# Tanh recurrence and top-two expert feed-forward, with layer norms and residuals

A Trainium2 kernel in raw Bass, and a series of changes to it. Each change is traced through the code, then its result is given.

The kernel gives each engine its own instruction stream and orders the streams only with semaphores, which count such things as groups, time steps or tiles. It first normalises the tokens, projects them, runs a tanh recurrence between the vector and scalar engines, and splits the transposed expert weights into high and low halves in SBUF. It then routes each token to two experts: GpSimd scatters rows into `x_sorted`, and `tiles` records the row offset and the expert of each of `MT` listed tiles. The tile loop loads 128 rows on the sync queue, transposes them, runs the gate, up and down products on the tensor engine with evacuation by the scalar and vector engines, and stores to `y_listed`. Most working buffers have two slots, each reused only after a wait that covers its earlier reader, and a last loop gathers, weights, normalises and adds the residual.

## The inputs

The reference program's inputs, by name, type and shape:

~~~text
L0_attn_x: float32 [32, 256, 128]
L0_attn_A: float32 [128]
L0_attn_B_w: float32 [128, 128]
L0_attn_Wo: float32 [128, 128]
L0_attn_bo: float32 [128]
L0_ffn_gate_w: float32 [8, 128]
L0_ffn_wg: float32 [8, 512, 128]
L0_ffn_wu: float32 [8, 512, 128]
L0_ffn_wd: float32 [8, 128, 512]
~~~

## The kernel

This version passes the check below.

~~~python
from contextlib import ExitStack
import concourse.bass as bass
from concourse import mybir
F32 = mybir.dt.float32
F32R = mybir.dt.float32r
BF16 = mybir.dt.bfloat16
I32 = mybir.dt.int32
U32 = mybir.dt.uint32
ALU = mybir.AluOpType
ACT = mybir.ActivationFunctionType
AX = mybir.AxisListType
P = 128
EPS = 1e-5
def wait_for(eng, sem, value):
    if isinstance(value, int) and value <= 0:
        return
    eng.wait_ge(sem, value)
def wait_apart(eng, settled, sem, value):
    if not isinstance(value, int):
        eng.lower_val(value)
    eng.wait_ge(settled, 1)
    eng.wait_ge(sem, value)
def in_pairs(eng, lo, hi, step):
    if lo == 0:
        step(0, 0)
        step(1, 1)
        lo = 2
    if lo < hi:
        with eng.Fori(lo // 2, hi // 2) as i:
            step(2 * i, 0)
            step(2 * i + 1, 1)
def build(nc, x, A, B_w, Wo, bo, gate_w, wg, wu, wd, out):
    NB, S, D = x.shape
    E, I, _ = wg.shape
    TPT = P // NB
    NT = S // TPT
    GT = 4
    NG = NT // GT
    NCH = 4
    GPC = NG // NCH
    IC = I // P
    NTOK = NT * P
    CAP = NTOK + P
    MT = 2 * NTOK // P + E
    SPARE = E * CAP
    ROWS = SPARE + E * P
    assert D == P and NB * TPT == P and NG % 2 == 0 and MT % 2 == 0 and I == GT * P
    x_sorted = nc.dram_tensor("x_sorted", [ROWS, D], F32, kind="Internal").ap()
    y_listed = nc.dram_tensor("y_listed", [MT * P, D], F32, kind="Internal").ap()
    ctx = ExitStack()
    with ctx:
        def sb(name, shape, dt=F32):
            return ctx.enter_context(nc.sbuf_tensor(name, shape, dt))
        def sem(name):
            return ctx.enter_context(nc.semaphore(name))
        ps = ctx.enter_context(nc.psum_tensor("ps", [P, 8, 512], F32))
        X = sb("X", [P, NT, D])
        H = sb("H", [P, NT, P])
        wg_hi, wg_lo = sb("wg_hi", [P, E * I], F32R), sb("wg_lo", [P, E * I], F32R)
        wu_hi, wu_lo = sb("wu_hi", [P, E * I], F32R), sb("wu_lo", [P, E * I], F32R)
        wd_hi, wd_lo = sb("wd_hi", [P, E * I], F32R), sb("wd_lo", [P, E * I], F32R)
        ident = sb("ident", [P, P])
        below = sb("below", [P, P], BF16)
        ones_bf = sb("ones_bf", [P, P], BF16)
        ones_f = sb("ones_f", [P, P])
        below_f = sb("below_f", [E, E])
        half = sb("half", [P, GT])
        expert_id = sb("expert_id", [P, GT, E])
        expert_row = sb("expert_row", [P, GT, E])
        tile_no = sb("tile_no", [E, MT])
        ecol = sb("ecol", [E, 2])
        tail_row = sb("tail_row", [P, E])
        decay = sb("decay", [P, 1])
        a_col = sb("a_col", [P, 1])
        bo_row = sb("bo_row", [1, D])
        BwT, WoT = sb("BwT", [P, P]), sb("WoT", [P, P])
        gateT = sb("gateT", [P, E])
        small_w = sb("small_w", [P, 2, P])
        gate_in = sb("gate_in", [E, P])
        wstage = sb("wstage", [P, 2, 512])
        xT = sb("xT", [P, 2, 512])
        tmp = sb("tmp", [P, 2, 512])
        xh2 = sb("xh2", [P, 2, 512])
        hid = sb("hid", [P, 2, 512])
        hT_hi, hT_lo = sb("hT_hi", [P, 2, 512], F32R), sb("hT_lo", [P, 2, 512], F32R)
        xeT_hi, xeT_lo = sb("xeT_hi", [P, 2, P], F32R), sb("xeT_lo", [P, 2, P], F32R)
        y_out = sb("y_out", [P, 2, D])
        u_step = ps[:, 7, :]
        st = sb("st", [P, 2, GT, 6])
        mv = sb("mv", [P, 2, GT, 2])
        ve = sb("ve", [P, 2, GT])
        rs = sb("rs", [P, 2, GT])
        nmr = sb("nmr", [P, 2, GT])
        st2 = sb("st2", [P, 2, GT, 6])
        mv2 = sb("mv2", [P, 2, GT, 2])
        ve2 = sb("ve2", [P, 2, GT])
        rs2 = sb("rs2", [P, 2, GT])
        lg = sb("lg", [P, 2, GT, E])
        mx = sb("mx", [P, 2, GT, 8])
        mi = sb("mi", [P, 2, GT, 8], U32)
        oh = sb("oh", [P, 2, 2, GT, E])
        mem = sb("mem", [P, 2, GT, E], BF16)
        gsum = sb("gsum", [P, 2, E])
        msum = sb("msum", [P, 2, E], BF16)
        rank = sb("rank", [P, 2, GT, E])
        sel = sb("sel", [P, 2, 2, GT, E])
        pos = sb("pos", [P, 2, NT], I32)
        pos_w = sb("pos_w", [P, 2, 2, GT], I32)
        margin = sb("margin", [P, NT])
        th = sb("th", [P, NT])
        prob = sb("prob", [P, 2, NT])
        tail = sb("tail", [P, E], I32)
        cnt = sb("cnt", [E, 8])
        cnt_i = sb("cnt_i", [E, 2], I32)
        tb = sb("tb", [E, 4, MT])
        tiles = sb("tiles", [1, 2, MT], I32)
        tail_i = sb("tail_i", [P, E], I32)
        shift = sb("shift", [P, E])
        pos_f, pos_y, pos_t = sb("pos_f", [P, 2 * NT]), sb("pos_y", [P, 2 * NT]), sb("pos_t", [P, 2 * NT])
        zero = sb("zero", [P, D])
        x_in = [sem(f"x_in{c}") for c in range(NCH)]
        small_in, w_in0, w_in1 = sem("small_in"), sem("w_in0"), sem("w_in1")
        w_in = (w_in0, w_in1)
        pool_k, const_ok = sem("pool_k"), sem("const_ok")
        prep_t, prep_c = sem("prep_t"), sem("prep_c")
        w_t, w_hi_ok, w_lo_ok = sem("w_t"), sem("w_hi_ok"), sem("w_lo_ok")
        ln1_st, ln1_mv, ln1_ve, ln1_rs, ln1_x = (sem("ln1_" + n) for n in ("st", "mv", "ve", "rs", "x"))
        ln1_t, ln1_xT, bx_mm, bx_ok = sem("ln1_t"), sem("ln1_xT"), sem("bx_mm"), sem("bx_ok")
        u_ok, h_ok = sem("u_ok"), sem("h_ok")
        hs_ok, o_mm, o_st, o_mv, o_ve, o_rs, o_nm, o_n, x1_ok = (
            sem("o_" + n) for n in ("hs", "mm", "st", "mv", "ve", "rs", "nm", "n", "x1"))
        l2_st, l2_mv, l2_ve, l2_rs, l2_x, l2_t, l2_xT = (
            sem("l2_" + n) for n in ("st", "mv", "ve", "rs", "x", "t", "xT"))
        lg_mm, lg_ok, mx_ok, mi_ok, oh_ok, mem_ok, gs_ok, ms_ok = (
            sem(n) for n in ("lg_mm", "lg_ok", "mx_ok", "mi_ok", "oh_ok", "mem_ok", "gs_ok", "ms_ok"))
        rk_mm, rk_ok, sel_ok, pos_ok = (sem(n) for n in ("rk_mm", "rk_ok", "sel_ok", "pos_ok"))
        pos_kept, pos_back = sem("pos_kept"), sem("pos_back")
        scat = [sem("scat0"), sem("scat1")]
        yp, tl, ypos_ok = sem("yp"), sem("tl"), sem("ypos_ok")
        fill_ok = sem("fill_ok")
        c_mm, c_ok, t_ok = sem("c_mm"), sem("c_ok"), sem("t_ok")
        tiles_mm, tiles_ok, tail_ok, tailed = sem("tiles_mm"), sem("tiles_ok"), sem("tail_ok"), sem("tailed")
        xe_in = [sem("xe_in0"), sem("xe_in1")]
        xe_t, xe_hi, xe_lo = sem("xe_t"), sem("xe_hi"), sem("xe_lo")
        gu_mm, silu_ok, hid_ok, hT_t, hT_hi_ok, hT_lo_ok = (
            sem(n) for n in ("gu_mm", "silu_ok", "hid_ok", "hT_t", "hT_hi_ok", "hT_lo_ok"))
        y_mm, y_ok = sem("y_mm"), sem("y_ok")
        y_st = [sem("y_st0"), sem("y_st1")]
        th_ok, pr_ok = sem("th_ok"), sem("pr_ok")
        gath = [sem("gath0"), sem("gath1")]
        f_a, f_b, f_st, f_mv, f_ve, f_rs, f_n, f_ok = (
            sem("f_" + n) for n in ("a", "b", "st", "mv", "ve", "rs", "n", "ok"))
        out_ok = [sem("out_ok0"), sem("out_ok1")]
        NW = 3 * E
        def tiles4(buf, u):
            return buf[:, u, :].rearrange("p (k d) -> p k d", k=GT)
        block = ctx.enter_context(nc.Block())
        @block.sync
        def _(sp):
            for c in range(NCH):
                for s in range(TPT):
                    sp.dma_start(X[s * NB:(s + 1) * NB, c * (NT // NCH):(c + 1) * (NT // NCH), :],
                                 x[:, c * (S // NCH) + s:(c + 1) * (S // NCH):TPT, :]).then_inc(x_in[c], 16)
                if c == 0:
                    sp.dma_start(small_w[:, 0, :], B_w).then_inc(small_in, 16)
                    sp.dma_start(small_w[:, 1, :], Wo).then_inc(small_in, 16)
                    sp.dma_start(gate_in[:], gate_w).then_inc(small_in, 16)
                    sp.dma_start(bo_row[:], bo.rearrange("(a d) -> a d", a=1)).then_inc(small_in, 16)
                    sp.dma_start(a_col[:], A.rearrange("(d a) -> d a", a=1)).then_inc(small_in, 16)
            for which, w in enumerate((wg, wu, wd)):
                def load(e, u, which=which, w=w):
                    n = which * E + e
                    wait_for(sp, w_t, n - 1)
                    if which < 2:
                        src = w[bass.ds(e, 1), :, :].rearrange("a (k p) d -> p (a k) d", p=P)
                    else:
                        src = w[bass.ds(e, 1), :, :].rearrange("a d (k i) -> d (a k) i", i=P)
                    sp.dma_start(tiles4(wstage, u), src).then_inc(w_in[u], 16)
                if which == 0:
                    load(0, 0)
                    load(1, 1)
                with sp.Fori(1 if which == 0 else 0, E // 2) as i:
                    load(2 * i, 0)
                    load(2 * i + 1, 1)
            sp.wait_ge(tiles_ok, 1)
            sp.wait_ge(tailed, 16 * E)
            sp.wait_ge(fill_ok, 16 * E)
            for u in range(2):
                sp.wait_ge(scat[u], 16 * 2 * GT * NG // 2)
            def rows_of(n):
                return sp.value_load(tiles[0:1, 0, bass.ds(n, 1)], min_val=0, max_val=ROWS - P)
            def load_rows(n, u):
                wait_for(sp, xe_t, n - 1)
                sp.dma_start(wstage[:, u, 0:D], x_sorted[bass.ds(rows_of(n), P), :]).then_inc(xe_in[u], 16)
            def store_rows(n, u):
                sp.wait_ge(y_ok, n + 1)
                sp.dma_start(y_listed[bass.ds(n * P, P), :], y_out[:, u, :]).then_inc(y_st[u], 16)
            load_rows(0, 0)
            load_rows(1, 1)
            with sp.Fori(1, MT // 2) as i:
                for u in range(2):
                    load_rows(2 * i + u, u)
                    store_rows(2 * i + u - 2, u)
            store_rows(MT - 2, 0)
            store_rows(MT - 1, 1)
            def store_out(g, u):
                sp.wait_ge(f_ok, g + 1)
                for s in range(TPT):
                    dst = out.rearrange("b (g t s) d -> g s b t d", t=GT, s=TPT)
                    sp.dma_start(dst[bass.ds(g, 1), s].rearrange("a b t d -> (a b) t d"),
                                 tiles4(tmp, u)[s * NB:(s + 1) * NB]).then_inc(out_ok[u], 16)
            in_pairs(sp, 0, NG, store_out)
            for u in range(2):
                sp.wait_ge(out_ok[u], 16 * TPT * NG // 2)
        @block.gpsimd
        def _(pool):
            pool.memset(ident[:], 0.0).then_inc(pool_k, 1)
            pool.memset(below[:], 0.0).then_inc(pool_k, 1)
            pool.memset(below_f[:], 0.0).then_inc(pool_k, 1)
            pool.memset(ones_bf[:], 1.0).then_inc(const_ok, 1)
            pool.memset(ones_f[:], 1.0).then_inc(const_ok, 1)
            pool.memset(half[:], -0.5).then_inc(const_ok, 1)
            pool.memset(zero[:], 0.0).then_inc(const_ok, 1)
            pool.memset(msum[:], 0.0).then_inc(const_ok, 1)
            pool.wait_ge(pool_k, 3)
            pool.affine_select(out=ident[:], in_=ident[:], compare_op=ALU.not_equal, fill=1.0, base=0,
                               pattern=[[-1, P]], channel_multiplier=1).then_inc(const_ok, 1)
            pool.affine_select(out=below[:], in_=below[:], compare_op=ALU.is_ge, fill=1.0, base=0,
                               pattern=[[-1, P]], channel_multiplier=1).then_inc(const_ok, 1)
            pool.affine_select(out=below_f[:], in_=below_f[:], compare_op=ALU.is_ge, fill=1.0, base=0,
                               pattern=[[-1, E]], channel_multiplier=1).then_inc(const_ok, 1)
            iota = dict(allow_small_or_imprecise_dtypes=True)
            pool.iota(expert_id[:], [[0, GT], [1, E]], base=0, channel_multiplier=0, **iota).then_inc(const_ok, 1)
            pool.iota(expert_row[:], [[0, GT], [CAP, E]], base=0, channel_multiplier=0, **iota).then_inc(const_ok, 1)
            pool.iota(tile_no[:], [[1, MT]], base=0, channel_multiplier=0, **iota).then_inc(const_ok, 1)
            pool.iota(ecol[:, 0:1], [[0, 1]], base=0, channel_multiplier=1, **iota).then_inc(const_ok, 1)
            pool.iota(ecol[:, 1:2], [[0, 1]], base=0, channel_multiplier=CAP, **iota).then_inc(const_ok, 1)
            pool.iota(tail_row[:], [[CAP, E]], base=0, channel_multiplier=1, **iota).then_inc(const_ok, 1)
            pool.wait_ge(const_ok, 14)
            for k in range(E):
                pool.dma_start(x_sorted[SPARE + k * P:SPARE + (k + 1) * P, :], zero[:]).then_inc(fill_ok, 16)
            def power(ve_, rs_, ready, done):
                def step(g, u):
                    pool.wait_ge(ready, g + 1)
                    pool.tensor_tensor(rs_[:, u, :], ve_[:, u, :], half[:], ALU.pow).then_inc(done, 1)
                return step
            in_pairs(pool, 0, NG, power(ve, rs, ln1_ve, ln1_rs))
            def route(g, u):
                pool.wait_ge(o_ve, g + 1)
                pool.tensor_tensor(rs[:, u, :], ve[:, u, :], half[:], ALU.pow).then_inc(o_rs, 1)
                pool.wait_ge(o_n, GT * g + GT)
                pool.tensor_tensor(X[:, bass.ds(GT * g, GT), :], X[:, bass.ds(GT * g, GT), :],
                                   tiles4(tmp, u), ALU.add).then_inc(x1_ok, 1)
                pool.wait_ge(l2_ve, g + 1)
                pool.tensor_tensor(rs2[:, u, :], ve2[:, u, :], half[:], ALU.pow).then_inc(l2_rs, 1)
                pool.wait_ge(pos_ok, g + 1)
                pool.tensor_copy(pos[:, :, bass.ds(GT * g, GT)], pos_w[:, u, :, :]).then_inc(pos_kept, 1)
                for k in range(GT):
                    for c in range(2):
                        pool.indirect_dma_start(
                            out=x_sorted, out_offset=bass.IndirectOffsetOnAxis(
                                ap=pos_w[:, u, c, k:k + 1], axis=0),
                            in_=xh2[:, u, k * P:(k + 1) * P], in_offset=None,
                            bounds_check=ROWS - 1, oob_is_err=False).then_inc(scat[u], 16)
            in_pairs(pool, 0, NG, route)
            pool.wait_ge(tail_ok, 1)
            for e in range(E):
                pool.indirect_dma_start(
                    out=x_sorted, out_offset=bass.IndirectOffsetOnAxis(ap=tail[:, e:e + 1], axis=0),
                    in_=zero[:], in_offset=None, bounds_check=ROWS - 1, oob_is_err=False).then_inc(tailed, 16)
            for u in range(2):
                pool.wait_ge(y_st[u], 16 * MT // 2)
                pool.wait_ge(scat[u], 16 * 2 * GT * NG // 2)
            pool.wait_ge(ypos_ok, 1)
            def gather(g, u):
                wait_for(pool, f_b, GT * (g - 1))
                if not isinstance(g, int):
                    pool.wait_ge(gath[u], 8 * 2 * GT * (g - u))
                pool.tensor_copy(pos_w[:, u, :, :], pos[:, :, bass.ds(GT * g, GT)]).then_inc(pos_back, 1)
                wait_apart(pool, const_ok, pos_back, g + 1)
                for k in range(GT):
                    for c, buf in enumerate((xh2, hid)):
                        pool.indirect_dma_start(
                            out=buf[:, u, k * P:(k + 1) * P], out_offset=None, in_=y_listed,
                            in_offset=bass.IndirectOffsetOnAxis(
                                ap=pos_w[:, u, c, k:k + 1], axis=0),
                            bounds_check=MT * P - 1, oob_is_err=False).then_inc(gath[u], 16)
                pool.wait_ge(f_ve, g + 1)
                pool.tensor_tensor(rs[:, u, :], ve[:, u, :], half[:], ALU.pow).then_inc(f_rs, 1)
            in_pairs(pool, 0, NG, gather)
        @block.tensor
        def _(pe):
            pe.wait_ge(const_ok, 14)
            pe.wait_ge(small_in, 16 * 5)
            pe.transpose(ps[:, 0, 0:P], small_w[:, 0, :], ident[:])
            pe.transpose(ps[:, 0, P:2 * P], small_w[:, 1, :], ident[:])
            pe.transpose(ps[:, 0, 2 * P:2 * P + E], gate_in[:], ident[0:E, 0:E]).then_inc(prep_t, 1)
            pe.wait_ge(prep_c, 4)
            def bx_group(g, u):
                pe.wait_ge(ln1_x, GT * g + GT)
                wait_for(pe, ln1_xT, g - 1)
                for k in range(GT):
                    last = pe.transpose(ps[:, u, k * P:(k + 1) * P], xT[:, u, k * P:(k + 1) * P], ident[:])
                last.then_inc(ln1_t, 1)
                pe.wait_ge(ln1_xT, g + 1)
                wait_for(pe, bx_ok, g - 1)
                pe.matmul(ps[:, 2 + u, :], BwT[:], tmp[:, u, :], start=True, stop=True).then_inc(bx_mm, 1)
            in_pairs(pe, 0, NG, bx_group)
            def weight(n, u, i):
                pe.wait_ge(w_in[u], 16 * i + 16)
                wait_for(pe, w_lo_ok, n - 1)
                for k in range(IC):
                    last = pe.transpose(ps[:, 4 + u, k * P:(k + 1) * P], wstage[:, u, k * P:(k + 1) * P], ident[:])
                last.then_inc(w_t, 1)
            weight(0, 0, 0)
            weight(1, 1, 0)
            with pe.Fori(1, NW // 2) as i:
                weight(2 * i, 0, i)
                weight(2 * i + 1, 1, i)
            def attend(g, u):
                pe.wait_ge(hs_ok, g + 1)
                wait_for(pe, o_n, GT * (g - 1))
                pe.matmul(tiles4(ps, 4 + u), ones_f[0:1, :],
                          bo_row[:].rearrange("a (k d) -> a k d", k=1).broadcast_to([1, GT, D]),
                          start=True, stop=False)
                for k in range(GT):
                    last = pe.matmul(ps[:, 4 + u, k * P:(k + 1) * P], hid[:, u, k * P:(k + 1) * P], WoT[:],
                                     start=False, stop=k == GT - 1)
                last.then_inc(o_mm, 1)
                pe.wait_ge(l2_x, GT * g + GT)
                wait_for(pe, l2_xT, g - 1)
                for k in range(GT):
                    last = pe.transpose(ps[:, u, k * P:(k + 1) * P], xh2[:, u, k * P:(k + 1) * P], ident[:])
                last.then_inc(l2_t, 1)
                pe.wait_ge(l2_xT, g + 1)
                wait_for(pe, lg_ok, g - 1)
                for k in range(GT):
                    last = pe.matmul(ps[:, 2 + u, k * E:(k + 1) * E], xT[:, u, k * P:(k + 1) * P], gateT[:],
                                     start=True, stop=True)
                last.then_inc(lg_mm, 1)
                pe.wait_ge(mem_ok, g + 1)
                wait_for(pe, ms_ok, g)
                wait_for(pe, rk_ok, g - 1)
                rk = ps[:, 6 + u, 0:GT * E].rearrange("p (k e) -> p k e", k=GT)
                pe.matmul(rk, below[:], mem[:, u, :, :], start=True, stop=False)
                pe.matmul(rk, ones_bf[:], msum[:, (1 - u):(2 - u), :].broadcast_to([P, GT, E]),
                          start=False, stop=False)
                for k in range(GT - 1):
                    last = pe.matmul(rk[:, k + 1:GT, :], ones_bf[:],
                                     mem[:, u, k:k + 1, :].broadcast_to([P, GT - 1 - k, E]),
                                     start=False, stop=k == GT - 2)
                last.then_inc(rk_mm, 1)
            in_pairs(pe, 0, NG, attend)
            pe.wait_ge(ms_ok, NG)
            pe.wait_ge(rk_ok, NG)
            pe.matmul(ps[0:E, 0, 0:1], msum[:, 1, :], ones_bf[:, 0:1], start=True, stop=True)
            pe.matmul(ps[:, 0, E:2 * E], ones_bf[:], msum[:, 1, :], start=True, stop=True).then_inc(c_mm, 1)
            pe.wait_ge(c_ok, 1)
            pe.matmul(ps[0:E, 1, 0:1], below_f[:], cnt[:, 1:2], start=True, stop=True)
            pe.matmul(ps[0:E, 1, 1:2], ones_f[0:E, 0:E], cnt[:, 1:2], start=True, stop=True).then_inc(c_mm, 1)
            pe.wait_ge(t_ok, 1)
            pe.matmul(ps[0:1, 2, 0:MT], ones_f[0:E, 0:1], tb[:, 2, :], start=True, stop=True)
            pe.matmul(ps[0:1, 3, 0:MT], ones_f[0:E, 0:1], tb[:, 3, :], start=True, stop=True).then_inc(tiles_mm, 1)
            pe.wait_ge(tiles_ok, 1)
            pe.wait_ge(w_lo_ok, NW)
            pe.wait_ge(w_hi_ok, NW)
            def t_x(n, u, i):
                pe.wait_ge(xe_in[u], 16 * i + 16)
                wait_for(pe, xe_hi, n)
                wait_for(pe, xe_lo, n)
                pe.transpose(ps[:, 6, 0:P], wstage[:, u, 0:P], ident[:]).then_inc(xe_t, 1)
            def gate_up(n, u):
                pe.wait_ge(xe_hi, n + 1)
                pe.wait_ge(xe_lo, n + 1)
                wait_for(pe, hid_ok, n - 1)
                e = pe.value_load(tiles[0:1, 1, bass.ds(n, 1)], min_val=0, max_val=E - 1)
                for b, hi, lo in ((0, wg_hi, wg_lo), (2, wu_hi, wu_lo)):
                    acc = ps[:, b + u, :]
                    pe.matmul(acc, xeT_hi[:, u, :], hi[:, bass.ds(e * I, I)], start=True, stop=False)
                    pe.matmul(acc, xeT_hi[:, u, :], lo[:, bass.ds(e * I, I)], start=False, stop=False)
                    last = pe.matmul(acc, xeT_lo[:, u, :], hi[:, bass.ds(e * I, I)], start=False, stop=True)
                last.then_inc(gu_mm, 1)
            def t_h(n, u):
                pe.wait_ge(hid_ok, n + 1)
                wait_for(pe, hT_hi_ok, n - 1)
                wait_for(pe, hT_lo_ok, n - 1)
                for k in range(IC):
                    last = pe.transpose(ps[:, 4 + u, k * P:(k + 1) * P], hid[:, u, k * P:(k + 1) * P], ident[:])
                last.then_inc(hT_t, 1)
            def down(n, u):
                pe.wait_ge(hT_hi_ok, n + 1)
                pe.wait_ge(hT_lo_ok, n + 1)
                wait_for(pe, y_ok, n)
                e = pe.value_load(tiles[0:1, 1, bass.ds(n, 1)], min_val=0, max_val=E - 1)
                for k in range(IC):
                    h, l = hT_hi[:, u, k * P:(k + 1) * P], hT_lo[:, u, k * P:(k + 1) * P]
                    pe.matmul(ps[:, 7, 0:D], h, wd_hi[:, bass.ds(e * I + k * P, P)], start=k == 0, stop=False)
                    pe.matmul(ps[:, 7, 0:D], h, wd_lo[:, bass.ds(e * I + k * P, P)], start=False, stop=False)
                    last = pe.matmul(ps[:, 7, 0:D], l, wd_hi[:, bass.ds(e * I + k * P, P)],
                                     start=False, stop=k == IC - 1)
                last.then_inc(y_mm, 1)
            t_x(0, 0, 0)
            gate_up(0, 0)
            t_x(1, 1, 0)
            gate_up(1, 1)
            t_h(0, 0)
            with pe.Fori(1, MT // 2) as i:
                for u in range(2):
                    n = 2 * i + u
                    t_x(n, u, i)
                    gate_up(n, u)
                    t_h(n - 1, 1 - u)
                    down(n - 2, u)
            t_h(MT - 1, 1)
            down(MT - 2, 0)
            down(MT - 1, 1)
        @block.scalar
        def _(act):
            act.wait_ge(prep_c, 4)
            act.activation(decay[:], a_col[:], ACT.Exp, scale=-1.0).then_inc(prep_c, 1)
            def bx_group(g, u):
                act.wait_ge(ln1_t, g + 1)
                wait_for(act, bx_mm, g - 1)
                act.copy(tmp[:, u, :], ps[:, u, :]).then_inc(ln1_xT, 1)
                act.wait_ge(bx_mm, g + 1)
                act.copy(H[:, bass.ds(GT * g, GT), :], tiles4(ps, 2 + u)).then_inc(bx_ok, 1)
            in_pairs(act, 0, NG, bx_group)
            for which, (hi) in enumerate((wg_hi, wu_hi, wd_hi)):
                def high(e, u, which=which, hi=hi):
                    act.wait_ge(w_t, which * E + e + 1)
                    act.copy(hi[:, bass.ds(e * I, I)], ps[:, 4 + u, :]).then_inc(w_hi_ok, 1)
                with act.Fori(0, E // 2) as i:
                    high(2 * i, 0)
                    high(2 * i + 1, 1)
            with act.Fori(0, S // 2) as i:
                for u in range(2):
                    act.wait_ge(u_ok, 2 * i + u + 1)
                    act.activation(H[:].rearrange("p t c -> p (t c)")[:, bass.ds((2 * i + u) * NB, NB)],
                                   ps[:, 6 + u, 0:NB], ACT.Tanh).then_inc(h_ok, 1)
            def attend(g, u):
                act.wait_ge(h_ok, TPT * GT * g + TPT * GT)
                wait_for(act, o_mm, g - 1)
                act.copy(tiles4(hid, u), H[:, bass.ds(GT * g, GT), :]).then_inc(hs_ok, 1)
                act.wait_ge(o_nm, g + 1)
                wait_for(act, x1_ok, g - 1)
                for k in range(GT):
                    act.activation(tmp[:, u, k * P:(k + 1) * P], ps[:, 4 + u, k * P:(k + 1) * P], ACT.Identity,
                                   bias=nmr[:, u, k:k + 1], scale=rs[:, u, k:k + 1]).then_inc(o_n, 1)
                act.wait_ge(l2_t, g + 1)
                wait_for(act, lg_mm, g - 1)
                act.copy(xT[:, u, :], ps[:, u, :]).then_inc(l2_xT, 1)
            in_pairs(act, 0, NG, attend)
            act.wait_ge(lg_ok, NG)
            act.wait_ge(mx_ok, GT * NG + NG)
            act.activation(th[:], margin[:], ACT.Tanh, scale=0.5).then_inc(th_ok, 1)
            def xe_high(n, u):
                act.wait_ge(xe_t, n + 1)
                wait_for(act, gu_mm, n - 1)
                act.copy(xeT_hi[:, u, :], ps[:, 6, 0:P]).then_inc(xe_hi, 1)
            def silu(n, u):
                act.wait_ge(gu_mm, n + 1)
                wait_for(act, hid_ok, n - 1)
                act.activation(tmp[:, u, :], ps[:, u, :], ACT.Silu).then_inc(silu_ok, 1)
            def hT_high(n, u):
                act.wait_ge(hT_t, n + 1)
                wait_for(act, y_mm, n - 1)
                act.copy(hT_hi[:, u, :], ps[:, 4 + u, :]).then_inc(hT_hi_ok, 1)
            xe_high(0, 0)
            silu(0, 0)
            xe_high(1, 1)
            silu(1, 1)
            hT_high(0, 0)
            with act.Fori(1, MT // 2) as i:
                for u in range(2):
                    n = 2 * i + u
                    xe_high(n, u)
                    silu(n, u)
                    hT_high(n - 1, 1 - u)
            hT_high(MT - 1, 1)
        @block.vector
        def _(dve):
            dve.wait_ge(small_in, 16 * 5)
            dve.tensor_scalar(a_col[:], a_col[:], 10.0, None, ALU.min).then_inc(prep_c, 1)
            dve.wait_ge(prep_t, 1)
            dve.tensor_copy(BwT[:], ps[:, 0, 0:P]).then_inc(prep_c, 1)
            dve.tensor_copy(WoT[:], ps[:, 0, P:2 * P]).then_inc(prep_c, 1)
            dve.tensor_copy(gateT[:], ps[:, 0, 2 * P:2 * P + E]).then_inc(prep_c, 1)
            def stats(src, g, st_, mv_, ve_, u, s_st, s_mv, s_ve):
                for k in range(GT):
                    dve.bn_stats(st_[:, u, k, :], src(k)).then_inc(s_st, 1)
                wait_apart(dve, const_ok, s_st, GT * g + GT)
                for k in range(GT):
                    dve.bn_aggr(mv_[:, u, k, :], st_[:, u, k, :]).then_inc(s_mv, 1)
                dve.wait_ge(s_mv, GT * g + GT)
                dve.tensor_scalar(ve_[:, u, :], mv_[:, u, :, 1], EPS, None, ALU.add).then_inc(s_ve, 1)
            def ln1(g, u):
                wait_for(dve, ln1_rs, g - 1)
                stats(lambda k: X[:, bass.ds(GT * g + k, 1), :], g, st, mv, ve, u, ln1_st, ln1_mv, ln1_ve)
                dve.wait_ge(ln1_rs, g + 1)
                wait_for(dve, ln1_t, g - 1)
                for k in range(GT):
                    dve.tensor_scalar(xT[:, u, k * P:(k + 1) * P], X[:, bass.ds(GT * g + k, 1), :],
                                      mv[:, u, k, 0:1], rs[:, u, k:k + 1],
                                      ALU.subtract, ALU.mult).then_inc(ln1_x, 1)
            for c in range(NCH):
                dve.wait_ge(x_in[c], 16 * TPT)
                in_pairs(dve, c * GPC, (c + 1) * GPC, ln1)
            for which, (hi, lo) in enumerate(((wg_hi, wg_lo), (wu_hi, wu_lo), (wd_hi, wd_lo))):
                def low(e, u, which=which, hi=hi, lo=lo):
                    dve.wait_ge(w_hi_ok, which * E + e + 1)
                    dve.tensor_tensor(lo[:, bass.ds(e * I, I)], ps[:, 4 + u, :],
                                      hi[:, bass.ds(e * I, I)].bitcast(F32), ALU.subtract).then_inc(w_lo_ok, 1)
                with dve.Fori(0, E // 2) as i:
                    low(2 * i, 0)
                    low(2 * i + 1, 1)
            Hf = H[:].rearrange("p t c -> p (t c)")
            dve.wait_ge(prep_c, 5)
            dve.wait_ge(bx_ok, NG)
            dve.tensor_copy(ps[:, 6, 0:NB], Hf[:, 0:NB]).then_inc(u_ok, 1)
            def linear(t, u):
                dve.wait_ge(h_ok, t)
                dve.scalar_tensor_tensor(out=ps[:, 6 + u, 0:NB], in0=Hf[:, bass.ds((t - 1) * NB, NB)],
                                         scalar=decay[:, 0:1], in1=Hf[:, bass.ds(t * NB, NB)],
                                         op0=ALU.mult, op1=ALU.add).then_inc(u_ok, 1)
            linear(1, 1)
            with dve.Fori(1, S // 2) as i:
                linear(2 * i, 0)
                linear(2 * i + 1, 1)
            def attend(g, u):
                dve.wait_ge(o_mm, g + 1)
                stats(lambda k: ps[:, 4 + u, k * P:(k + 1) * P], g, st, mv, ve, u, o_st, o_mv, o_ve)
                dve.wait_ge(o_rs, g + 1)
                dve.scalar_tensor_tensor(out=nmr[:, u, :], in0=mv[:, u, :, 0], scalar=-1.0, in1=rs[:, u, :],
                                         op0=ALU.mult, op1=ALU.mult).then_inc(o_nm, 1)
                dve.wait_ge(x1_ok, g + 1)
                stats(lambda k: X[:, bass.ds(GT * g + k, 1), :], g, st2, mv2, ve2, u, l2_st, l2_mv, l2_ve)
                dve.wait_ge(l2_rs, g + 1)
                if not isinstance(g, int):
                    dve.wait_ge(scat[u], 8 * 2 * GT * (g - u))
                for k in range(GT):
                    dve.tensor_scalar(xh2[:, u, k * P:(k + 1) * P], X[:, bass.ds(GT * g + k, 1), :],
                                      mv2[:, u, k, 0:1], rs2[:, u, k:k + 1],
                                      ALU.subtract, ALU.mult).then_inc(l2_x, 1)
                dve.wait_ge(lg_mm, g + 1)
                dve.tensor_copy(lg[:, u, :, :], ps[:, 2 + u, 0:GT * E].rearrange("p (k e) -> p k e", k=GT)
                                ).then_inc(lg_ok, 1)
                wait_apart(dve, const_ok, lg_ok, g + 1)
                for k in range(GT):
                    dve.max(out=mx[:, u, k, :], in_=lg[:, u, k, :]).then_inc(mx_ok, 1)
                wait_apart(dve, const_ok, mx_ok, (GT + 1) * g + GT)
                for k in range(GT):
                    dve.max_index(mi[:, u, k, :], mx[:, u, k, :], lg[:, u, k, :]).then_inc(mi_ok, 1)
                dve.tensor_tensor(margin[:, bass.ds(GT * g, GT)], mx[:, u, :, 0], mx[:, u, :, 1],
                                  ALU.subtract).then_inc(mx_ok, 1)
                dve.wait_ge(mi_ok, GT * g + GT)
                for c in range(2):
                    dve.tensor_tensor(oh[:, u, c, :, :], expert_id[:],
                                      mi[:, u, :, c:c + 1].broadcast_to([P, GT, E]),
                                      ALU.is_equal).then_inc(oh_ok, 1)
                dve.wait_ge(oh_ok, 2 * g + 2)
                dve.tensor_tensor(mem[:, u, :, :], oh[:, u, 0, :, :], oh[:, u, 1, :, :], ALU.add).then_inc(mem_ok, 1)
                dve.wait_ge(mem_ok, g + 1)
                dve.tensor_reduce(gsum[:, u, :], mem[:, u, :, :].rearrange("p k e -> p e k"), AX.X,
                                  ALU.add).then_inc(gs_ok, 1)
                dve.wait_ge(gs_ok, g + 1)
                wait_for(dve, ms_ok, g)
                wait_for(dve, rk_mm, g)
                dve.tensor_tensor(msum[:, u, :], gsum[:, u, :], msum[:, 1 - u, :], ALU.add).then_inc(ms_ok, 1)
                dve.wait_ge(rk_mm, g + 1)
                dve.tensor_tensor(rank[:, u, :, :], ps[:, 6 + u, 0:GT * E].rearrange("p (k e) -> p k e", k=GT),
                                  expert_row[:], ALU.add).then_inc(rk_ok, 1)
                dve.wait_ge(rk_ok, g + 1)
                for c in range(2):
                    dve.tensor_tensor(sel[:, u, c, :, :], oh[:, u, c, :, :], rank[:, u, :, :],
                                      ALU.mult).then_inc(sel_ok, 1)
                dve.wait_ge(sel_ok, 2 * g + 2)
                wait_for(dve, pos_kept, g - 1)
                with nc.allow_low_precision(reason="whole numbers below 2^24"):
                    dve.tensor_reduce(pos_w[:, u, :, :], sel[:, u, :, :, :], AX.X, ALU.add).then_inc(pos_ok, 1)
            dve.wait_ge(const_ok, 14)
            in_pairs(dve, 0, NG, attend)
            dve.wait_ge(c_mm, 1)
            cs = sem("cs")
            dve.tensor_scalar(cnt_i[:, 0:1], ps[0:E, 0, 0:1], float(P - 1), None, ALU.add).then_inc(cs, 1)
            dve.tensor_tensor(tail[:], ps[:, 0, E:2 * E], tail_row[:], ALU.add).then_inc(tail_ok, 1)
            dve.tensor_scalar(tail_i[:], ps[:, 0, E:2 * E], float(P - 1), None, ALU.add).then_inc(tl, 1)
            dve.wait_ge(tl, 1)
            dve.tensor_single_scalar(tail_i[:], tail_i[:], 7, ALU.arith_shift_right).then_inc(tl, 1)
            dve.wait_ge(tl, 2)
            dve.tensor_scalar(shift[:], tail_i[:], float(P), -float(CAP), ALU.mult, ALU.add).then_inc(tl, 1)
            dve.wait_ge(cs, 1)
            dve.tensor_single_scalar(cnt_i[:, 1:2], cnt_i[:, 0:1], 7, ALU.arith_shift_right).then_inc(cs, 1)
            dve.wait_ge(cs, 2)
            dve.tensor_copy(cnt[:, 1:2], cnt_i[:, 1:2]).then_inc(c_ok, 1)
            dve.wait_ge(c_ok, 1)
            dve.wait_ge(c_mm, 2)
            dve.tensor_copy(cnt[:, 2:3], ps[0:E, 1, 0:1]).then_inc(cs, 1)
            dve.tensor_tensor(cnt[:, 3:4], ps[0:E, 1, 0:1], cnt[:, 1:2], ALU.add).then_inc(cs, 1)
            dve.tensor_copy(cnt[:, 6:7], ps[0:E, 1, 1:2]).then_inc(cs, 1)
            dve.wait_ge(cs, 5)
            dve.scalar_tensor_tensor(out=cnt[:, 4:5], in0=cnt[:, 2:3], scalar=-float(P), in1=ecol[:, 1:2],
                                     op0=ALU.mult, op1=ALU.add).then_inc(cs, 1)
            dve.tensor_scalar(cnt[:, 5:6], cnt[:, 6:7], -float(P), float(SPARE), ALU.mult, ALU.add
                              ).then_inc(cs, 1)
            dve.tensor_scalar(tb[:, 0, :], tile_no[:], cnt[:, 2:3], None, ALU.is_ge).then_inc(cs, 1)
            dve.wait_ge(cs, 8)
            dve.scalar_tensor_tensor(out=tb[:, 1, :], in0=tile_no[:], scalar=cnt[:, 3:4], in1=tb[:, 0, :],
                                     op0=ALU.is_lt, op1=ALU.mult).then_inc(cs, 1)
            dve.tensor_scalar(tb[:, 2, :], tile_no[:], float(P), cnt[:, 4:5], ALU.mult, ALU.add).then_inc(cs, 1)
            dve.wait_ge(cs, 10)
            dve.tensor_tensor(tb[:, 2, :], tb[:, 2, :], tb[:, 1, :], ALU.mult).then_inc(cs, 1)
            dve.tensor_scalar(tb[:, 3, :], tb[:, 1, :], ecol[:, 0:1], None, ALU.mult).then_inc(cs, 1)
            dve.tensor_scalar(tb[0:1, 0, :], tile_no[0:1, :], cnt[0:1, 6:7], None, ALU.is_ge).then_inc(cs, 1)
            dve.wait_ge(cs, 13)
            dve.tensor_scalar(tb[0:1, 1, :], tile_no[0:1, :], float(P), cnt[0:1, 5:6], ALU.mult,
                              ALU.add).then_inc(cs, 1)
            dve.wait_ge(cs, 14)
            dve.tensor_tensor(tb[0:1, 1, :], tb[0:1, 1, :], tb[0:1, 0, :], ALU.mult).then_inc(cs, 1)
            dve.wait_ge(cs, 15)
            dve.tensor_tensor(tb[0:1, 2, :], tb[0:1, 2, :], tb[0:1, 1, :], ALU.add).then_inc(t_ok, 1)
            dve.wait_ge(tiles_mm, 1)
            dve.tensor_copy(tiles[:, 0, :], ps[0:1, 2, 0:MT]).then_inc(cs, 1)
            dve.wait_ge(cs, 16)
            dve.tensor_copy(tiles[:, 1, :], ps[0:1, 3, 0:MT]).then_inc(tiles_ok, 1)
            dve.wait_ge(th_ok, 1)
            dve.tensor_scalar(prob[:, 0, :], th[:], 0.5, 0.5, ALU.mult, ALU.add).then_inc(pr_ok, 1)
            dve.tensor_scalar(prob[:, 1, :], th[:], -0.5, 0.5, ALU.mult, ALU.add).then_inc(pr_ok, 1)
            dve.wait_ge(pos_kept, NG)
            dve.tensor_copy(pos_f[:], pos[:].rearrange("p c t -> p (c t)")).then_inc(yp, 1)
            dve.wait_ge(yp, 1)
            dve.wait_ge(tl, 3)
            dve.tensor_copy(pos_y[:], pos_f[:]).then_inc(yp, 1)
            for e in range(1, E):
                dve.wait_ge(yp, 2 * e)
                dve.tensor_scalar(pos_t[:], pos_f[:], float(e * CAP), shift[:, e - 1:e], ALU.is_ge,
                                  ALU.mult).then_inc(yp, 1)
                dve.wait_ge(yp, 2 * e + 1)
                dve.tensor_tensor(pos_y[:], pos_y[:], pos_t[:], ALU.add).then_inc(yp, 1)
            dve.wait_ge(yp, 2 * E)
            dve.tensor_copy(pos[:].rearrange("p c t -> p (c t)"), pos_y[:]).then_inc(ypos_ok, 1)
            def xe_low(n, u):
                dve.wait_ge(xe_hi, n + 1)
                wait_for(dve, gu_mm, n - 1)
                dve.tensor_tensor(xeT_lo[:, u, :], ps[:, 6, 0:P], xeT_hi[:, u, :].bitcast(F32),
                                  ALU.subtract).then_inc(xe_lo, 1)
            def hidden(n, u):
                dve.wait_ge(silu_ok, n + 1)
                wait_for(dve, hT_t, n - 1)
                dve.tensor_tensor(hid[:, u, :], tmp[:, u, :], ps[:, 2 + u, :], ALU.mult).then_inc(hid_ok, 1)
            def hT_low(n, u):
                dve.wait_ge(hT_hi_ok, n + 1)
                wait_for(dve, y_mm, n - 1)
                dve.tensor_tensor(hT_lo[:, u, :], ps[:, 4 + u, :], hT_hi[:, u, :].bitcast(F32),
                                  ALU.subtract).then_inc(hT_lo_ok, 1)
            def y_copy(n, u, i):
                dve.wait_ge(y_mm, n + 1)
                wait_for(dve, y_st[u], 16 * i)
                dve.tensor_copy(y_out[:, u, :], ps[:, 7, 0:D]).then_inc(y_ok, 1)
            xe_low(0, 0)
            hidden(0, 0)
            xe_low(1, 1)
            hidden(1, 1)
            hT_low(0, 0)
            with dve.Fori(1, MT // 2) as i:
                for u in range(2):
                    n = 2 * i + u
                    xe_low(n, u)
                    hidden(n, u)
                    hT_low(n - 1, 1 - u)
                    y_copy(n - 2, u, i - 1)
            hT_low(MT - 1, 1)
            y_copy(MT - 2, 0, MT // 2 - 1)
            y_copy(MT - 1, 1, MT // 2 - 1)
            dve.wait_ge(pr_ok, 2)
            def finish(g, u):
                if isinstance(g, int):
                    dve.wait_ge(gath[u], 16 * 2 * GT)
                else:
                    dve.wait_ge(gath[u], 8 * 2 * GT * (g - u) + 16 * 2 * GT)
                    dve.wait_ge(out_ok[u], 8 * TPT * (g - u))
                for k in range(GT):
                    c = slice(k * P, (k + 1) * P)
                    dve.tensor_scalar(tmp[:, u, c], xh2[:, u, c], prob[:, 0, bass.ds(GT * g + k, 1)], None,
                                      ALU.mult).then_inc(f_a, 1)
                dve.wait_ge(f_a, GT * g + GT)
                for k in range(GT):
                    c = slice(k * P, (k + 1) * P)
                    dve.scalar_tensor_tensor(out=tmp[:, u, c], in0=hid[:, u, c],
                                             scalar=prob[:, 1, bass.ds(GT * g + k, 1)], in1=tmp[:, u, c],
                                             op0=ALU.mult, op1=ALU.add).then_inc(f_b, 1)
                dve.wait_ge(f_b, GT * g + GT)
                stats(lambda k: tmp[:, u, k * P:(k + 1) * P], g, st, mv, ve, u, f_st, f_mv, f_ve)
                dve.wait_ge(f_rs, g + 1)
                for k in range(GT):
                    c = slice(k * P, (k + 1) * P)
                    dve.tensor_scalar(tmp[:, u, c], tmp[:, u, c], mv[:, u, k, 0:1], rs[:, u, k:k + 1],
                                      ALU.subtract, ALU.mult).then_inc(f_n, 1)
                dve.wait_ge(f_n, GT * g + GT)
                dve.tensor_tensor(tiles4(tmp, u), tiles4(tmp, u), X[:, bass.ds(GT * g, GT), :],
                                  ALU.add).then_inc(f_ok, 1)
            in_pairs(dve, 0, NG, finish)
_INS = ['L0_attn_x', 'L0_attn_A', 'L0_attn_B_w', 'L0_attn_Wo', 'L0_attn_bo', 'L0_ffn_gate_w',
        'L0_ffn_wg', 'L0_ffn_wu', 'L0_ffn_wd']
def kernel(**inputs):
    import numpy as _np
    import concourse.bacc as _bacc
    from concourse import mybir as _mybir
    from concourse.bass_utils import run_bass_kernel_spmd as _run
    nc = _bacc.Bacc("TRN2", target_bir_lowering=False, num_devices=1)
    arrays, args = {}, []
    for name in _INS:
        a = _np.ascontiguousarray(inputs[name])
        arrays[f"in_{name}_dram"] = a
        args.append(nc.dram_tensor(f"in_{name}_dram", a.shape, _mybir.dt.from_np(a.dtype),
                                   kind="ExternalInput").ap())
    shape = inputs['L0_attn_x'].shape
    args.append(nc.dram_tensor("out_0_dram", shape, _mybir.dt.float32, kind="ExternalOutput").ap())
    build(nc, *args)
    r = _run(nc, [arrays], core_ids=[0])
    return r.results[0]["out_0_dram"]
~~~

## The check

Each version is built for the chip and then run in the instruction-level simulator with its race detector on. The run must end, and the outputs must be finite and agree with the reference within bounds. A version can fail by a data race (a PSUM bank conflict among them), a semaphore race, a deadlock, NaN or inf, wrong values, a read of memory that it has not written, or a refusal by the build. The simulator fills memory that was never written with NaN and refuses most reads of bytes that still belong to an earlier tile.

## Change 1, to the kernel above

~~~diff
--- before.py
+++ after.py
@@ -469,7 +469,6 @@
             silu(0, 0)
             xe_high(1, 1)
             silu(1, 1)
-            hT_high(0, 0)
             with act.Fori(1, MT // 2) as i:
                 for u in range(2):
                     n = 2 * i + u
~~~

This removes the scalar engine's `hT_high(0, 0)` call before its loop over the listed tiles, leaving the calls inside and after the loop as they were. Two things are to be checked: whether `hT_hi[:, 0, :]` holds tile 0 before `down(0, 0)` reads it, and whether `hT_hi_ok` still reaches, tile for tile, every count that `hT_low`, `t_h` and `down` wait for.

`hT_high(n, u)` is the only writer of `hT_hi[:, u, :]` here. The calls that remain are `hT_high(n - 1, 1 - u)` from `n` = 2, which covers tiles 1 to `MT - 2`, and `hT_high(MT - 1, 1)`. Slot 0 is first written by tile 2. `down(0, 0)` waits for `hT_hi_ok` of 1, which tile 1's copy into slot 1 would satisfy. Tile 0 is therefore never copied, and that count would not show it. `down(0, 0)` comes after `gate_up(2, 0)` on the tensor engine, so another wait is met first.

The counts total `MT - 1`, one short, and the lack shows at once. The vector engine calls `hT_low(0, 0)` before its loop and waits for `hT_hi_ok` of 1 while it is 0. The first increment is `hT_high(1, 1)`, behind `silu(2, 0)`, which needs `gu_mm` of 3; two tiles have given 2. `gate_up(2, 0)` needs `xe_lo` of 3, also at 2. The third comes from `xe_low(2, 0)`, which stands behind `hT_low(0, 0)`. The circle is vector, scalar, tensor, vector, and no engine can move.

Verdict: it deadlocks.

Result: the version deadlocked.

~~~text
DeadlockException: Deadlock detected!
simulate(): machine quiescent with 6 timeline(s) still parked — deadlock:
  Core 0: DVE waits for ACT, ACT waits for PE, PE waits for DVE.
  The program has branches, so an instruction said to be still to come may never run.
  Core 0: DVE is stuck at I-2758 (TensorTensor, kernel.py:652): hT_hi_ok (Sem177) is 0 and must be >= 1. ACT I-1683 (TensorCopy, kernel.py:467) would add 1, but comes 3 instructions after I-1677, where ACT is stuck; 2 more instructions would add to it.
  Core 0: ACT is stuck at I-1677 (EventSemaphore, just before kernel.py:463): gu_mm (Sem173) is 2 and must be >= 3. PE I-1093 (Matmult, kernel.py:381) would add 1, but comes 14 instructions after I-1059, where PE is stuck; 1 more instruction would add to it.
[cut]
~~~

## Change 2, to the kernel above

~~~diff
--- before.py
+++ after.py
@@ -42,9 +42,10 @@
     NTOK = NT * P
     CAP = NTOK + P
     MT = 2 * NTOK // P + E
+    XB = 4
     SPARE = E * CAP
     ROWS = SPARE + E * P
-    assert D == P and NB * TPT == P and NG % 2 == 0 and MT % 2 == 0 and I == GT * P
+    assert D == P and NB * TPT == P and NG % 2 == 0 and MT % XB == 0 and XB % 2 == 0 and I == GT * P
     x_sorted = nc.dram_tensor("x_sorted", [ROWS, D], F32, kind="Internal").ap()
     y_listed = nc.dram_tensor("y_listed", [MT * P, D], F32, kind="Internal").ap()
     ctx = ExitStack()
@@ -85,6 +86,7 @@
         hT_hi, hT_lo = sb("hT_hi", [P, 2, 512], F32R), sb("hT_lo", [P, 2, 512], F32R)
         xeT_hi, xeT_lo = sb("xeT_hi", [P, 2, P], F32R), sb("xeT_lo", [P, 2, P], F32R)
         y_out = sb("y_out", [P, 2, D])
+        xe = wstage[:, 0, :].rearrange("p (b d) -> p b d", b=XB)
         u_step = ps[:, 7, :]
         st = sb("st", [P, 2, GT, 6])
         mv = sb("mv", [P, 2, GT, 2])
@@ -140,7 +142,7 @@
         fill_ok = sem("fill_ok")
         c_mm, c_ok, t_ok = sem("c_mm"), sem("c_ok"), sem("t_ok")
         tiles_mm, tiles_ok, tail_ok, tailed = sem("tiles_mm"), sem("tiles_ok"), sem("tail_ok"), sem("tailed")
-        xe_in = [sem("xe_in0"), sem("xe_in1")]
+        xe_in = [sem(f"xe_in{b}") for b in range(XB)]
         xe_t, xe_hi, xe_lo = sem("xe_t"), sem("xe_hi"), sem("xe_lo")
         gu_mm, silu_ok, hid_ok, hT_t, hT_hi_ok, hT_lo_ok = (
             sem(n) for n in ("gu_mm", "silu_ok", "hid_ok", "hT_t", "hT_hi_ok", "hT_lo_ok"))
@@ -182,6 +184,7 @@
                 with sp.Fori(1 if which == 0 else 0, E // 2) as i:
                     load(2 * i, 0)
                     load(2 * i + 1, 1)
+            sp.wait_ge(w_t, NW)
             sp.wait_ge(tiles_ok, 1)
             sp.wait_ge(tailed, 16 * E)
             sp.wait_ge(fill_ok, 16 * E)
@@ -189,20 +192,20 @@
                 sp.wait_ge(scat[u], 16 * 2 * GT * NG // 2)
             def rows_of(n):
                 return sp.value_load(tiles[0:1, 0, bass.ds(n, 1)], min_val=0, max_val=ROWS - P)
-            def load_rows(n, u):
-                wait_for(sp, xe_t, n - 1)
-                sp.dma_start(wstage[:, u, 0:D], x_sorted[bass.ds(rows_of(n), P), :]).then_inc(xe_in[u], 16)
+            def load_rows(n, b):
+                wait_for(sp, xe_t, n - XB + 1)
+                sp.dma_start(xe[:, b, :], x_sorted[bass.ds(rows_of(n), P), :]).then_inc(xe_in[b], 16)
             def store_rows(n, u):
                 sp.wait_ge(y_ok, n + 1)
                 sp.dma_start(y_listed[bass.ds(n * P, P), :], y_out[:, u, :]).then_inc(y_st[u], 16)
-            load_rows(0, 0)
-            load_rows(1, 1)
-            with sp.Fori(1, MT // 2) as i:
-                for u in range(2):
-                    load_rows(2 * i + u, u)
-                    store_rows(2 * i + u - 2, u)
-            store_rows(MT - 2, 0)
-            store_rows(MT - 1, 1)
+            for b in range(XB):
+                load_rows(b, b)
+            with sp.Fori(1, MT // XB) as i:
+                for b in range(XB):
+                    load_rows(XB * i + b, b)
+                    store_rows(XB * i + b - XB, b % 2)
+            for b in range(XB):
+                store_rows(MT - XB + b, b % 2)
             def store_out(g, u):
                 sp.wait_ge(f_ok, g + 1)
                 for s in range(TPT):
@@ -364,16 +367,16 @@
             pe.wait_ge(tiles_ok, 1)
             pe.wait_ge(w_lo_ok, NW)
             pe.wait_ge(w_hi_ok, NW)
-            def t_x(n, u, i):
-                pe.wait_ge(xe_in[u], 16 * i + 16)
+            def t_x(n, b, i):
+                pe.wait_ge(xe_in[b], 16 * i + 16)
                 wait_for(pe, xe_hi, n)
                 wait_for(pe, xe_lo, n)
-                pe.transpose(ps[:, 6, 0:P], wstage[:, u, 0:P], ident[:]).then_inc(xe_t, 1)
+                pe.transpose(ps[:, 6, 0:P], xe[:, b, :], ident[:]).then_inc(xe_t, 1)
             def gate_up(n, u):
+                e = pe.value_load(tiles[0:1, 1, bass.ds(n, 1)], min_val=0, max_val=E - 1)
                 pe.wait_ge(xe_hi, n + 1)
                 pe.wait_ge(xe_lo, n + 1)
                 wait_for(pe, hid_ok, n - 1)
-                e = pe.value_load(tiles[0:1, 1, bass.ds(n, 1)], min_val=0, max_val=E - 1)
                 for b, hi, lo in ((0, wg_hi, wg_lo), (2, wu_hi, wu_lo)):
                     acc = ps[:, b + u, :]
                     pe.matmul(acc, xeT_hi[:, u, :], hi[:, bass.ds(e * I, I)], start=True, stop=False)
@@ -403,14 +406,22 @@
             gate_up(0, 0)
             t_x(1, 1, 0)
             gate_up(1, 1)
+            t_x(2, 2, 0)
             t_h(0, 0)
-            with pe.Fori(1, MT // 2) as i:
-                for u in range(2):
-                    n = 2 * i + u
-                    t_x(n, u, i)
-                    gate_up(n, u)
-                    t_h(n - 1, 1 - u)
-                    down(n - 2, u)
+            gate_up(2, 0)
+            t_x(3, 3, 0)
+            t_h(1, 1)
+            down(0, 0)
+            gate_up(3, 1)
+            with pe.Fori(1, MT // XB) as i:
+                for b in range(XB):
+                    n = XB * i + b
+                    t_x(n, b, i)
+                    t_h(n - 2, b % 2)
+                    down(n - 3, 1 - b % 2)
+                    gate_up(n, b % 2)
+            t_h(MT - 2, 0)
+            down(MT - 3, 1)
             t_h(MT - 1, 1)
             down(MT - 2, 0)
             down(MT - 1, 1)
@@ -469,13 +480,17 @@
             silu(0, 0)
             xe_high(1, 1)
             silu(1, 1)
-            hT_high(0, 0)
-            with act.Fori(1, MT // 2) as i:
+            for n in (2, 3):
+                xe_high(n, n % 2)
+                hT_high(n - 2, n % 2)
+                silu(n, n % 2)
+            with act.Fori(2, MT // 2) as i:
                 for u in range(2):
                     n = 2 * i + u
                     xe_high(n, u)
+                    hT_high(n - 2, u)
                     silu(n, u)
-                    hT_high(n - 1, 1 - u)
+            hT_high(MT - 2, 0)
             hT_high(MT - 1, 1)
         @block.vector
         def _(dve):
@@ -660,14 +675,22 @@
             hidden(0, 0)
             xe_low(1, 1)
             hidden(1, 1)
+            xe_low(2, 0)
             hT_low(0, 0)
-            with dve.Fori(1, MT // 2) as i:
+            hidden(2, 0)
+            xe_low(3, 1)
+            hT_low(1, 1)
+            y_copy(0, 0, 0)
+            hidden(3, 1)
+            with dve.Fori(2, MT // 2) as i:
                 for u in range(2):
                     n = 2 * i + u
                     xe_low(n, u)
+                    hT_low(n - 2, u)
+                    y_copy(n - 3, 1 - u, i - 2 if u == 0 else i - 1)
                     hidden(n, u)
-                    hT_low(n - 1, 1 - u)
-                    y_copy(n - 2, u, i - 1)
+            hT_low(MT - 2, 0)
+            y_copy(MT - 3, 1, MT // 2 - 2)
             hT_low(MT - 1, 1)
             y_copy(MT - 2, 0, MT // 2 - 1)
             y_copy(MT - 1, 1, MT // 2 - 1)
~~~

This loads expert rows into four quarters of `wstage[:, 0, :]` and reorders the tile loops so that hidden transposes, down projections and stores run further behind. Two things are to be checked: whether every weight transpose has read `wstage` before `load_rows` overwrites it, and whether the waits of `load_rows`, `store_rows`, `t_x`, `hT_high`, `hT_low` and `y_copy` form no cycle in the new orders.

`weight` reads `wstage[:, u, :]` in `IC` transposes and increments `w_t` on the last. The Trainium skill's TensorE page says matmuls complete in program order, so that count covers the earlier ones. `weight` runs `NW` times, and `sp.wait_ge(w_t, NW)` precedes the first `load_rows`. No weight read is left. Later, `load_rows(n, b)` waits for `xe_t` of `n` - 3, the transpose of tile `n` - 4 that used the same quarter, and `t_x` waits for that quarter's own 16 per load.

For `n` ≥ 4 the four streams merge into one order: `load_rows(n)`, `store_rows(n-4)`, `t_x(n)`, `xe_high(n)`, `xe_low(n)`, `t_h(n-2)`, `hT_high(n-2)`, `hT_low(n-2)`, `down(n-3)`, `y_copy(n-3)`, `gate_up(n)`, `silu(n)`, `hidden(n)`.

Every wait points backwards in it. `store_rows(n-4)` needs `y_copy(n-4)` from step `n` - 1. `t_h(n-2)` needs `hidden(n-2)`. `hT_high` and `hT_low` need `down(n-4)`. `y_copy(n-3)` needs `store_rows(n-5)`, and its `i - 2` or `i - 1` counts that slot's earlier stores. The peeled tiles and tails keep this order, so no cycle forms.

Verdict: it passes the check.

Result: the version passed the check.

## Change 3, on top of change 2

~~~diff
--- before.py
+++ after.py
@@ -200,12 +200,14 @@
                 sp.dma_start(y_listed[bass.ds(n * P, P), :], y_out[:, u, :]).then_inc(y_st[u], 16)
             for b in range(XB):
                 load_rows(b, b)
+            store_rows(0, 0)
+            store_rows(1, 1)
             with sp.Fori(1, MT // XB) as i:
                 for b in range(XB):
                     load_rows(XB * i + b, b)
-                    store_rows(XB * i + b - XB, b % 2)
-            for b in range(XB):
-                store_rows(MT - XB + b, b % 2)
+                    store_rows(XB * i + b - 2, b % 2)
+            store_rows(MT - 2, 0)
+            store_rows(MT - 1, 1)
             def store_out(g, u):
                 sp.wait_ge(f_ok, g + 1)
                 for s in range(TPT):
@@ -391,10 +393,10 @@
                     last = pe.transpose(ps[:, 4 + u, k * P:(k + 1) * P], hid[:, u, k * P:(k + 1) * P], ident[:])
                 last.then_inc(hT_t, 1)
             def down(n, u):
+                e = pe.value_load(tiles[0:1, 1, bass.ds(n, 1)], min_val=0, max_val=E - 1)
                 pe.wait_ge(hT_hi_ok, n + 1)
                 pe.wait_ge(hT_lo_ok, n + 1)
                 wait_for(pe, y_ok, n)
-                e = pe.value_load(tiles[0:1, 1, bass.ds(n, 1)], min_val=0, max_val=E - 1)
                 for k in range(IC):
                     h, l = hT_hi[:, u, k * P:(k + 1) * P], hT_lo[:, u, k * P:(k + 1) * P]
                     pe.matmul(ps[:, 7, 0:D], h, wd_hi[:, bass.ds(e * I + k * P, P)], start=k == 0, stop=False)
~~~

This stores tiles 0 and 1 before the sync engine's loop, stores tile `n - 2` after loading tile `n`, and moves the `value_load` in `down` ahead of its waits. Two things are to be checked: whether `y_ok` can reach 2 for `store_rows(1, 1)` with only the first four tiles loaded, and whether each `y_copy` finds its `y_out` slot released by the matching `y_st` count.

The sync engine issues `load_rows` for tiles 0 to 3, then `store_rows(0, 0)` and `store_rows(1, 1)`, and only then enters the loop that starts with `load_rows(4, 0)`. On the vector engine `y_copy(0, 0, 0)` stands before the loop, so `y_ok` reaches 1. Tile 1's `y_copy` is in the first pass, at `n` = 4, behind `xe_low(4, 0)`.

`xe_low(4, 0)` needs `xe_hi` of 5, and four tiles have given 4. `xe_high(4, 0)` needs `xe_t` of 5, also at 4. `t_x(4, 0, 1)` needs `xe_in[0]` of 32, but only `load_rows(0, 0)` has added 16. The other 16 belong to `load_rows(4, 0)`, queued behind `store_rows(1, 1)`, which waits for `y_ok` of 2. Sync waits for vector, vector for scalar, scalar for tensor, and tensor for sync.

The `y_out` slots are in order: tile 1 needs `y_st[1]` of 0, and tile 2 needs the 16 from `store_rows(0, 0)`. The moved `value_load` reads `tiles` after `pe.wait_ge(tiles_ok, 1)`. Four loaded tiles do not let `y_ok` reach 2, so the engines stop.

Verdict: it deadlocks.

Result: the version deadlocked.

~~~text
DeadlockException: Deadlock detected!
simulate(): machine quiescent with 5 timeline(s) still parked — deadlock:
  Core 0: SP waits for DVE, DVE waits for ACT, ACT waits for PE, PE waits for SP.
  The program has branches, so an instruction said to be still to come may never run.
  Core 0: SP is stuck at I-219 (DMACopy, kernel.py:200): y_ok (Sem182) is 1 and must be >= 2. DVE I-3325 (TensorCopy, kernel.py:675) would add 1, but comes 6 instructions after I-3309, where DVE is stuck; 4 more instructions would add to it.
  Core 0: DVE is stuck at I-3309 (RegisterAlu, just before kernel.py:661): xe_hi (Sem173) is 4 and must be >= 5. ACT I-2193 (TensorCopy, kernel.py:472) would add 1, but comes 1 instruction after I-2191, where ACT is stuck; 1 more instruction would add to it.
[cut]
~~~
